# A change to a kernel

A Trainium2 kernel in Tile. Each change is traced through the code before it is run; then its result is given, and at the end why.

## The inputs

The reference program's inputs, by name, type and shape:

~~~text
x: float32 [6250, 128]
src: int32 [106250]
dst: int32 [106250]
edge_type_6: int32 [106250]
edge_weight: float32 [106250]
node_type_4: int32 [6250]
L0_gnn_Wk: float32 [4, 128, 128]
L0_gnn_Wq: float32 [4, 128, 128]
L0_gnn_Wv: float32 [4, 128, 128]
L0_gnn_Wa: float32 [4, 128, 128]
L0_gnn_rel_pri: float32 [8, 6]
L0_gnn_rel_att: float32 [8, 6, 16, 16]
L0_gnn_rel_msg: float32 [8, 6, 16, 16]
L0_gnn_skip: float32 [4]
L0_gnn_ln_gamma: float32 [128]
L0_gnn_ln_beta: float32 [128]
L1_gnn_W1: float32 [128, 128]
L1_gnn_b1: float32 [128]
L1_gnn_W2: float32 [128, 128]
L1_gnn_b2: float32 [128]
L1_gnn_W3: float32 [128, 128]
L1_gnn_b3: float32 [128]
L1_gnn_g1: float32 [128]
L1_gnn_be1: float32 [128]
L1_gnn_g2: float32 [128]
L1_gnn_be2: float32 [128]
L1_gnn_g3: float32 [128]
L1_gnn_be3: float32 [128]
~~~

## The kernel

This version passes the check below. Parts that the changes do not touch are left out, as marked.

~~~python
from contextlib import ExitStack
import concourse.bass as bass
import concourse.tile as tile
from concourse import mybir
from concourse.bass import ds
from concourse.masks import make_identity
from concourse._compat import with_exitstack
F32 = mybir.dt.float32
I32 = mybir.dt.int32
AF = mybir.ActivationFunctionType
ALU = mybir.AluOpType
AX = mybir.AxisListType
PSUM = bass.MemoryType.PSUM
DRAM = bass.MemoryType.DRAM
P = 128
H, D, R, T = 8, 16, 6, 4
SC = 15
SE = SC * P
HALO = 48
FRONT = 64
BIG = 1e30
NEG = -3.0e38
PADV = 16384.0
EPS = 1e-5
DC = 32
NODE = R * 2 * P + P
STRIDE = (R + 1) * 2 * P
AW = P + DC + 1
def cdiv(a, b):
    return -(-a // b)
class Gnn:
    def __init__(self, ctx, tc, a):
        self.ctx, self.tc, self.nc, self.a = ctx, tc, tc.nc, a
        self.N, self.E = a["x"].shape[0], a["src"].shape[0]
        assert a["x"].shape[1] == P
        self.NT = cdiv(self.N, P)
        self.NB = cdiv(self.N, 4 * P)
        self.NC = cdiv(self.E, P)
        self.CB = cdiv(self.NC, P)
        self.G = cdiv(self.NC, SC)
        self.NA = self.NT * P + P
    def dview(self, ap, off, dims):
        return bass.AP(tensor=ap.tensor, offset=ap.offset + off, ap=dims)
    def tile_rows(self, t):
        return min(P, self.N - t * P)
    def load_rows(self, eng, t, src, shift):
        n = self.E - shift
        full = n // P
        nb, r, rem = full // P, full % P, n % P
        if nb:
            eng.dma_start(t[:, 0:nb, :], self.dview(src, shift, [[P, P], [P * P, nb], [1, P]]))
        if r:
            eng.dma_start(t[0:r, nb, :], self.dview(src, shift + nb * P * P, [[P, r], [1, P]]))
        if rem:
            eng.dma_start(t[r:r + 1, nb, 0:rem], self.dview(src, shift + full * P, [[P, 1], [1, rem]]))
    def edges(self):
        nc, tc, a = self.nc, self.tc, self.a
        E, G, CB, NC = self.E, self.G, self.CB, self.NC
        W = CB * P
        keep = self.keep
        self.idxT = keep.tile([P, W], I32, name="idxT")
        self.srcT = keep.tile([P, W], I32, name="srcT")
        self.relT = keep.tile([P, W], F32, name="relT")
        self.ewT = keep.tile([P, W], F32, name="ewT")
        self.dstp = self.dram.tile([FRONT + W * P + FRONT], F32, name="dstp")
        self.basei = keep.tile([1, G], I32, name="basei")
        self.basepS = keep.tile([P, G], F32, name="basepS")
        self.flag = keep.tile([1, 1], I32, name="flag")
        with tc.tile_pool(name="eg", bufs=1) as sb, tc.tile_pool(name="egp", bufs=2, space=PSUM) as ps:
            def ints(src, shift, pad, nm, eng):
                ti = sb.tile([P, CB, P], I32, name=nm + "i", tag="ti", bufs=2)
                nc.vector.memset(ti, int(pad))
                self.load_rows(eng, ti, src, shift)
                tf = sb.tile([P, CB, P], F32, name=nm + "f")
                nc.vector.tensor_copy(tf, ti)
                return tf
# ... lines 77 to 79 left out
            wf = sb.tile([P, CB, P], F32, name="wf")
            nc.gpsimd.memset(wf, 0.0)
            self.load_rows(nc.scalar, wf, a["edge_weight"], 0)
            dS = sb.tile([P, CB, P], F32, name="dS")
            nc.vector.tensor_scalar(dS, d0, BIG, None, op0=ALU.mult)
            nc.sync.dma_start(self.dview(self.dstp, FRONT, [[P, P], [P * P, CB], [1, P]]), dS)
            fr = sb.tile([2, FRONT], F32, name="fr")
            nc.vector.memset(fr, -1e36)
            nc.sync.dma_start(self.dview(self.dstp, 0, [[FRONT + W * P, 2], [1, FRONT]]), fr)
            bl = sb.tile([1, 2, G], I32, name="bl")
            nc.scalar.dma_start(bl[:, 0, :], self.dview(a["dst"], 0, [[SE, 1], [SE, G]]))
            if G > 1:
                nc.scalar.dma_start(bl[:, 1, 0:G - 1], self.dview(a["dst"], SE - 1, [[SE, 1], [SE, G - 1]]))
            nc.scalar.dma_start(bl[:, 1, G - 1:G], self.dview(a["dst"], E - 1, [[SE, 1], [1, 1]]))
            nc.vector.tensor_copy(self.basei, bl[:, 0, :])
            bf = sb.tile([1, 2, G], F32, name="bf")
            nc.vector.tensor_copy(bf, bl)
            pb = ps.tile([P, G], F32, name="pb", tag="pb")
            nc.tensor.matmul(pb, self.ones[0:1, :], bf[:, 0, :], start=True, stop=True)
            base = sb.tile([P, G], F32, name="base")
            nc.vector.tensor_copy(base, pb)
            nc.vector.tensor_scalar(self.basepS, base, self.iotap, BIG, op0=ALU.add, op1=ALU.mult)
            fi = sb.tile([P, CB, P], F32, name="fi")
            nc.vector.scalar_tensor_tensor(fi, sf, float(R + 1), ef, op0=ALU.mult, op1=ALU.add)
            dT = sb.tile([P, W], F32, name="dT")
            for b in range(CB):
                pt = ps.tile([P, 4, P], F32, name="pt", tag="pt")
                for i, s in enumerate((fi, sf, d0, wf)):
                    nc.tensor.transpose(pt[:, i, :], s[:, b, :], self.ident)
                cs = slice(b * P, b * P + P)
# ... lines 110 to 114 left out
            nc.vector.tensor_tensor(
                self.relT[:, 0:gf * SC].rearrange("p (g c) -> p g c", c=SC),
                dT[:, 0:gf * SC].rearrange("p (g c) -> p g c", c=SC),
                base[:, 0:gf].unsqueeze(2).to_broadcast([P, gf, SC]), op=ALU.subtract)
            if gf * SC < W:
                rest = slice(gf * SC, W)
                nc.vector.tensor_scalar(self.relT[:, rest], dT[:, rest], base[:, G - 1:G], None, op0=ALU.subtract)
            d1 = ints(a["dst"], 1, PADV, "d1", nc.sync)
            dh = ints(a["dst"], HALO, 2 * PADV, "dh", nc.scalar)
            sl = sb.tile([P, 3], F32, name="sl")
            nc.vector.tensor_sub(d1, d1, d0)
            nc.vector.tensor_reduce(sl[:, 0:1], d1, axis=AX.XY, op=ALU.min)
            nc.vector.tensor_sub(dh, dh, d0)
            nc.vector.tensor_reduce(sl[:, 1:2], dh, axis=AX.XY, op=ALU.min)
            nc.vector.tensor_scalar(sl[:, 1:2], sl[:, 1:2], -1.0, None, op0=ALU.add)
            nc.vector.tensor_tensor(sl[:, 2:3], sl[:, 0:1], sl[:, 1:2], op=ALU.min)
            pf = ps.tile([1, P], F32, name="pf", tag="pb")
            nc.tensor.transpose(pf, sl[:, 2:3], self.ident)
            lo = sb.tile([1, 3 * G + P], F32, name="lo")
            nc.vector.tensor_copy(lo[:, 3 * G:], pf)
            nc.vector.tensor_sub(lo[:, 0:G], bf[:, 0, :], bf[:, 1, :])
            nc.vector.tensor_scalar(lo[:, 0:G], lo[:, 0:G], float(P - 1), None, op0=ALU.add)
            lim = sb.tile([1, G], F32, name="lim")
            for g in range(G):
                nc.gpsimd.memset(lim[:, g:g + 1], float(self.low(g)))
            nc.vector.tensor_sub(lo[:, G:2 * G], bf[:, 0, :], lim)
            nc.vector.tensor_scalar(lo[:, 2 * G:3 * G], bf[:, 0, :], -1.0, float(self.N - 1), op0=ALU.mult, op1=ALU.add)
            mn = sb.tile([1, 1], F32, name="mn")
            nc.vector.tensor_reduce(mn, lo, axis=AX.X, op=ALU.min)
            nc.vector.tensor_scalar(mn, mn, 0.0, None, op0=ALU.is_ge)
            nc.vector.tensor_copy(self.flag, mn)
    def low(self, g):
        return max(0, (SE * g * self.N) // self.E - 96)
    def consts(self):
        nc, tc, a = self.nc, self.tc, self.a
        N, NT = self.N, self.NT
        keep = self.keep
        self.ident = keep.tile([P, P], F32, name="ident")
        make_identity(nc, self.ident)
        self.ones = keep.tile([P, P], F32, name="ones")
        nc.vector.memset(self.ones, 1.0)
        ii = keep.tile([P, P], I32, name="ii")
        nc.gpsimd.iota(ii, pattern=[[1, P]], base=0, channel_multiplier=0)
        self.iota = keep.tile([P, P], F32, name="iota")
        nc.vector.tensor_copy(self.iota, ii)
        ip = keep.tile([P, 1], I32, name="ip")
        nc.gpsimd.iota(ip, pattern=[[0, 1]], base=0, channel_multiplier=1)
        self.iotap = keep.tile([P, 1], F32, name="iotap")
        nc.vector.tensor_copy(self.iotap, ip)
        self.Ex = keep.tile([H, P], F32, name="Ex")
        nc.vector.memset(self.Ex, 1.0)
        nc.gpsimd.affine_select(self.Ex, self.Ex, pattern=[[1, P]], compare_op=ALU.is_ge, fill=0.0, base=0, channel_multiplier=-D)
        nc.gpsimd.affine_select(self.Ex, self.Ex, pattern=[[-1, P]], compare_op=ALU.is_ge, fill=0.0, base=D - 1, channel_multiplier=D)
        self.Wa = keep.tile([P, T, P], F32, name="Wa")
        nc.scalar.dma_start(self.Wa, a["L0_gnn_Wa"].rearrange("t i o -> i t o"))
        self.gb = keep.tile([P, 2, P], F32, name="gb")
        nc.scalar.dma_start(self.gb[:, 0, :], a["L0_gnn_ln_gamma"].partition_broadcast(P))
        nc.scalar.dma_start(self.gb[:, 1, :], a["L0_gnn_ln_beta"].partition_broadcast(P))
        self.Wl = keep.tile([P, 3, P], F32, name="Wl")
        self.bn = keep.tile([P, 3, 3], F32, name="bn")
# ... lines 175 to 178 left out
        self.mg = keep.tile([P, NT, T], F32, name="mg")
        self.cx = keep.tile([P, NT], F32, name="cx")
        with tc.tile_pool(name="ct", bufs=1) as sb, tc.tile_pool(name="ctp", bufs=1, space=PSUM) as ps:
            ti = sb.tile([NT, P], I32, name="ti")
            nc.vector.memset(ti, T)
            f = N // P
            if f:
                nc.sync.dma_start(ti[0:f, :], self.dview(a["node_type_4"], 0, [[P, f], [1, P]]))
            if N % P:
                nc.sync.dma_start(ti[f:f + 1, 0:N % P], self.dview(a["node_type_4"], f * P, [[P, 1], [1, N % P]]))
            tf = sb.tile([NT, P], F32, name="tf")
            nc.vector.tensor_copy(tf, ti)
            pt = ps.tile([P, NT], F32, name="pt")
            nc.tensor.transpose(pt, tf, self.ident[0:NT, 0:NT])
            ntp = self.ntp = keep.tile([P, NT], F32, name="ntp")
            nc.vector.tensor_copy(ntp, pt)
            sk = sb.tile([P, T], F32, name="sk")
# ... lines 196 to 199 left out
            for k in range(T):
                nc.vector.tensor_scalar(self.mg[:, :, k], ntp, float(k), sk[:, k:k + 1], op0=ALU.is_equal, op1=ALU.mult)
            nc.vector.tensor_reduce(self.cx, self.mg, axis=AX.X, op=ALU.add)
            nc.vector.tensor_scalar(self.cx, self.cx, -1.0, 2.0, op0=ALU.mult, op1=ALU.add)
    def sort_nodes(self, sb, ps):
        nc = self.nc
        N, NT, NS = self.N, self.NT, self.NS
        M = sb.tile([P, T, NT], F32, name="M")
        for k in range(T):
            nc.vector.tensor_scalar(M[:, k, :], self.ntp, float(k), None, op0=ALU.is_equal)
        Ls = sb.tile([P, P], F32, name="Ls")
        nc.gpsimd.affine_select(Ls, self.ones, pattern=[[1, P]], compare_op=ALU.is_ge, fill=0.0, base=-1, channel_multiplier=-1)
        Mf = M.rearrange("p k t -> p (k t)")
        cnt = ps.tile([P, T * NT], F32, name="cnt", tag="s0")
        nc.tensor.matmul(cnt, self.ones, Mf, start=True, stop=True)
        pre = ps.tile([P, T * NT], F32, name="pre", tag="s1")
        nc.tensor.matmul(pre, Ls, Mf, start=True, stop=True)
        zz = sb.tile([P, T * NT], F32, name="zz")
        nc.vector.memset(zz, 0.0)
        C = sb.tile([P, T * NT], F32, name="C")
        nc.vector.tensor_tensor_scan(C, cnt, zz, 0.0, op0=ALU.add, op1=ALU.add)
        pos = sb.tile([P, T, NT], F32, name="pos")
# ... lines 222 to 224 left out
        A = sb.tile([P, T], F32, name="A")
        Dk = sb.tile([P, T], F32, name="Dk")
        nc.vector.memset(A, 0.0)
        nc.vector.memset(Dk, 0.0)
        ei = sb.tile([P, T], I32, name="ei")
        for k in range(1, T):
            e = C[:, k * NT - 1:k * NT]
            nc.vector.tensor_scalar(ei[:, k:k + 1], e, Dk[:, k - 1:k], float(P - 1), op0=ALU.add, op1=ALU.add)
            nc.vector.tensor_scalar(ei[:, k:k + 1], ei[:, k:k + 1], 7, 7, op0=ALU.arith_shift_right, op1=ALU.logical_shift_left)
            nc.vector.tensor_copy(A[:, k:k + 1], ei[:, k:k + 1])
# ... lines 235 to 237 left out
        pp = sb.tile([P, NT], F32, name="pp")
        nc.vector.tensor_reduce(pp, pos.rearrange("p k t -> p t k"), axis=AX.X, op=ALU.add)
        val = sb.tile([P, NT], F32, name="val")
        nc.vector.tensor_reduce(val, M.rearrange("p k t -> p t k"), axis=AX.X, op=ALU.add)
        pi = sb.tile([P, 3, NT], I32, name="pi")
        nc.vector.tensor_copy(pi[:, 0, :], pp)
        nc.vector.tensor_scalar(pi[:, 1, :], pi[:, 0, :], 7, None, op0=ALU.arith_shift_right)
        nc.vector.tensor_scalar(pi[:, 2, :], pi[:, 0, :], P - 1, None, op0=ALU.bitwise_and)
        hl = sb.tile([P, 2, NT], F32, name="hl")
        nc.vector.tensor_copy(hl, pi[:, 1:3, :])
        nc.vector.scalar_tensor_tensor(hl[:, 0, :], hl[:, 0, :], 1.0, val, op0=ALU.add, op1=ALU.mult)
        nc.vector.tensor_scalar(hl[:, 0, :], hl[:, 0, :], -1.0, None, op0=ALU.add)
        ni = sb.tile([P, NT], I32, name="ni")
        nc.gpsimd.iota(ni, pattern=[[P, NT]], base=0, channel_multiplier=1)
        nf = sb.tile([P, NT], F32, name="nf")
        nc.vector.tensor_copy(nf, ni)
        oh = sb.tile([P, NT, 2, NS], F32, name="oh")
        ol = sb.tile([P, NT, P], F32, name="ol")
        perm = ps.tile([P, 2 * NS], F32, name="perm", tag="s0")
        step = 13
        for t0 in range(0, NT, step):
            n = min(step, NT - t0)
            ts = slice(t0, t0 + n)
            nc.vector.tensor_tensor(oh[:, ts, 1, :], self.iota[:, 0:NS].unsqueeze(1).to_broadcast([P, n, NS]),
                                    hl[:, 0, ts].unsqueeze(2).to_broadcast([P, n, NS]), op=ALU.is_equal)
            nc.vector.tensor_tensor(oh[:, ts, 0, :], oh[:, ts, 1, :], nf[:, ts].unsqueeze(2).to_broadcast([P, n, NS]), op=ALU.mult)
            nc.vector.tensor_tensor(ol[:, ts, :], self.iota.unsqueeze(1).to_broadcast([P, n, P]),
                                    hl[:, 1, ts].unsqueeze(2).to_broadcast([P, n, P]), op=ALU.is_equal)
            for t in range(t0, t0 + n):
                nc.tensor.matmul(perm, ol[:, t, :], oh[:, t].rearrange("p a s -> p (a s)"), start=(t == 0), stop=(t == NT - 1))
        nc.vector.tensor_copy(self.permG, perm[:, 0:NS])
        tr = sb.tile([P, NS], F32, name="tr")
        nc.vector.tensor_scalar(tr, perm[:, NS:2 * NS], -float(self.NA), float(self.NA), op0=ALU.mult, op1=ALU.add)
        nc.vector.tensor_add(tr, tr, perm[:, 0:NS])
        nc.vector.tensor_copy(self.permS, tr)
        nc.vector.tensor_scalar(A, A, 1.0 / P, None, op0=ALU.mult)
        ty = sb.tile([1, NS], F32, name="ty")
        nc.vector.tensor_scalar(ty, self.iota[0:1, 0:NS], A[0:1, 1:2], None, op0=ALU.is_ge)
        for k in range(2, T):
            nc.vector.scalar_tensor_tensor(ty, self.iota[0:1, 0:NS], A[0:1, k:k + 1], ty, op0=ALU.is_ge, op1=ALU.add)
        nc.vector.tensor_scalar(ty, ty, float(NODE), None, op0=ALU.mult)
        nc.vector.tensor_copy(self.wofs, ty)
    def weights(self, sb, ps):
        nc, a = self.nc, self.a
        W3 = []
        for i, nm in enumerate(("Wk", "Wv")):
            w = sb.tile([P, T, P], F32, name="w" + nm)
            nc.sync.dma_start(w, a["L0_gnn_" + nm].rearrange("t i o -> i t o"))
            W3.append(w)
        wc = self.wc.rearrange("p (t c) -> p t c", c=NODE)
        nc.sync.dma_start(wc[:, :, R * 2 * P:], a["L0_gnn_Wq"].rearrange("t i o -> i t o"))
        BD = []
        for i, nm in enumerate(("rel_att", "rel_msg")):
            bd = sb.tile([P, R, P], F32, name="bd" + nm)
            nc.gpsimd.memset(bd, 0.0)
            for h in range(H):
                s = slice(h * D, h * D + D)
                nc.scalar.dma_start(bd[s, :, s], a["L0_gnn_" + nm][h].rearrange("r d o -> d r o"))
            BD.append(bd)
        pr = sb.tile([P, R], F32, name="pr")
        for h in range(H):
            nc.scalar.dma_start(pr[h * D:h * D + D, :], a["L0_gnn_rel_pri"][h].partition_broadcast(D))
        nc.vector.tensor_scalar(pr, pr, D ** -0.5, None, op0=ALU.mult)
        nc.vector.tensor_tensor(BD[0], BD[0], pr.unsqueeze(2).to_broadcast([P, R, P]), op=ALU.mult)
        wT = sb.tile([P, 2, T, P], F32, name="wT")
        for j in range(2):
            pw = ps.tile([P, T, P], F32, name="pw", tag="s1")
            for k in range(T):
                nc.tensor.transpose(pw[:, k, :], W3[j][:, k, :], self.ident)
            nc.scalar.copy(wT[:, j], pw)
        for k in range(T):
            for j in range(2):
                for hf in range(2):
                    pw = ps.tile([P, 3, P], F32, name="pw2", tag="w", bufs=3)
                    nc.tensor.matmul(pw.rearrange("p r f -> p (r f)"), wT[:, j, k, :],
                                     BD[j][:, 3 * hf:3 * hf + 3, :].rearrange("p r f -> p (r f)"), start=True, stop=True)
                    o = wc[:, k, 0:R * 2 * P].rearrange("p (r j f) -> p r j f", j=2, f=P)[:, 3 * hf:3 * hf + 3, j, :]
                    nc.scalar.copy(o, pw)
    def nodes(self):
        nc, tc, a = self.nc, self.tc, self.a
        N, NT, NB = self.N, self.NT, self.NB
        self.NS = NS = (N + T * (P - 1)) // P
        self.node = self.dram.tile([(self.NA + 1) * STRIDE], F32, name="node")
        rows = self.NA + 1
        self.node_rows = self.dview(self.node, 0, [[STRIDE, rows], [1, STRIDE]])
        self.kv = self.dview(self.node, 0, [[2 * P, rows * (R + 1)], [1, 2 * P]])
        self.qt = self.dview(self.node, R * 2 * P, [[STRIDE, rows], [1, P]])
        with tc.tile_pool(name="nw", bufs=1) as wb:
            self.permG = wb.tile([P, NS], I32, name="permG")
            self.permS = wb.tile([P, NS], I32, name="permS")
            self.wofs = wb.tile([1, NS], I32, name="wofs")
            self.wc = wb.tile([P, T * NODE], F32, name="wc")
            with tc.tile_pool(name="ns", bufs=1) as sb, tc.tile_pool(name="nsp", bufs=1, space=PSUM) as ps:
                self.sort_nodes(sb, ps)
                self.weights(sb, ps)
                zq = sb.tile([P, STRIDE], F32, name="zq")
                nc.vector.memset(zq, 0.0)
                n0 = N
                while n0 < rows:
                    n = min(P, rows - n0)
                    nc.sync.dma_start(self.dview(self.node, n0 * STRIDE, [[STRIDE, n], [1, STRIDE]]), zq[0:n, :])
                    n0 += n
            self.edges()
            with tc.tile_pool(name="nd", bufs=3) as sb, tc.tile_pool(name="ndp", bufs=2, space=PSUM) as ps:
                last = None
                rowt = []
                for i in range(6):
                    row = sb.tile([P, STRIDE], F32, name=f"row{i}", tag=f"row{i}", bufs=1)
                    nc.gpsimd.memset(row[:, NODE:], 0.0)
                    rowt.append(row)
                xst, xTt = {}, {}
                def fetch(s):
                    if s < NS:
                        xs = xst[s] = sb.tile([P, P], F32, name="xs", tag="xs", bufs=8)
                        nc.gpsimd.indirect_dma_start(out=xs, out_offset=None, in_=a["x"],
                                                     in_offset=bass.IndirectOffsetOnAxis(ap=self.permG[:, s:s + 1], axis=0))
                def turn(s):
                    if s < NS:
                        px = ps.tile([P, P], F32, name="px", tag="px")
                        nc.tensor.transpose(px, xst.pop(s), self.ident)
                        xT = xTt[s] = sb.tile([P, P], F32, name="xT", tag="xT")
                        nc.vector.tensor_copy(xT, px)
                for s in range(6):
                    fetch(s)
                turn(0)
                for s in range(NS):
                    fetch(s + 6)
                    turn(s + 1)
                    xT = xTt.pop(s)
                    with ExitStack() as es:
                        if last is not None:
                            es.enter_context(tc.issue_after(last.ins))
                        wo = nc.tensor.value_load(self.wofs[0:1, s:s + 1], min_val=0, max_val=(T - 1) * NODE)
                    row = rowt[s % 6]
                    for i in range(4):
                        w = 4 * P if i < 3 else P
                        pr = ps.tile([P, 4 * P], F32, name="prow", tag="prow", bufs=4)
                        last = nc.tensor.matmul(pr[:, 0:w], xT, self.wc[:, ds(wo + i * 4 * P, w)], start=True, stop=True)
                        o = row[:, i * 4 * P:i * 4 * P + w]
                        if i == 1 or (i == 2 and s % 2):
                            nc.vector.tensor_copy(o, pr[:, 0:w])
                        else:
                            nc.scalar.copy(o, pr[:, 0:w])
                    nc.gpsimd.indirect_dma_start(out=self.node_rows, out_offset=bass.IndirectOffsetOnAxis(ap=self.permS[:, s:s + 1], axis=0),
                                                 in_=row, in_offset=None)
    def rsqrt(self, pool, out, v, shape, tag):
        nc = self.nc
        pr = shape[0]
        ti = pool.tile([P] + shape[1:], I32, name=tag + "i", tag=tag + "i")[0:pr]
        t = pool.tile([P] + shape[1:], F32, name=tag + "t", tag=tag + "t")[0:pr]
        nc.vector.tensor_scalar(ti, v.bitcast(I32), 1, None, op0=ALU.logical_shift_right)
        nc.vector.tensor_scalar(out.bitcast(I32), ti, -1.0, float(0x5F3759DF), op0=ALU.mult, op1=ALU.add)
        for c in (3.0, 12.0, 768.0):
            nc.vector.tensor_mul(t, out, out)
            nc.vector.tensor_mul(t, t, v)
            nc.vector.scalar_tensor_tensor(out, t, -c, out, op0=ALU.add, op1=ALU.mult)
        nc.vector.tensor_scalar(out, out, -1.0 / 8192, None, op0=ALU.mult)
    def aggr(self, pool, mv, src, n, tag):
        nc = self.nc
        for i in range(n):
            st = pool.tile([P, 6], F32, name=tag + "st", tag=tag + "st")
            nc.vector.bn_stats(st, src[:, i, :])
            nc.vector.bn_aggr(mv[:, i, :], st)
    def norm(self, pool, out, src, n, tag):
        nc = self.nc
        mv = pool.tile([P, 4, 2], F32, name=tag + "mv", tag=tag + "mv")
        self.aggr(pool, mv, src, n, tag)
        v = pool.tile([P, 4], F32, name=tag + "v", tag=tag + "v")
        r = pool.tile([P, 4], F32, name=tag + "r", tag=tag + "r")
        nc.vector.tensor_scalar(v[:, 0:n], mv[:, 0:n, 1], EPS, None, op0=ALU.add)
        self.rsqrt(pool, r[:, 0:n], v[:, 0:n], [P, 4][0:1] + [n], tag)
        b = pool.tile([P, 4], F32, name=tag + "b", tag=tag + "b")
        nc.vector.scalar_tensor_tensor(b[:, 0:n], mv[:, 0:n, 0], -1.0, r[:, 0:n], op0=ALU.mult, op1=ALU.mult)
        for i in range(n):
            nc.scalar.activation(out[:, i, :], src[:, i, :], AF.Identity, bias=b[:, i:i + 1], scale=r[:, i:i + 1])
    def epilogue(self, b, sb, ps):
        nc, a = self.nc, self.a
        N = self.N
# ... lines 416 to 422 left out
        xr = sb.tile([P, 4, P], F32, name="exr", tag="exr")
# ... lines 424 to 428 left out
        rd = sb.tile([H, 4 * P], F32, name="rd", tag="rd")
        nc.vector.tensor_scalar(rd[:, 0:cols], self.den[0:H, cs], 1e-9, None, op0=ALU.max)
        nc.vector.reciprocal(rd[:, 0:cols], rd[:, 0:cols])
        pe = ps.tile([P, 4 * P], F32, name="pe", tag="ep")
        nc.tensor.matmul(pe[:, 0:cols], self.Ex, rd[:, 0:cols], start=True, stop=True)
        hT = sb.tile([P, 4 * P], F32, name="hT", tag="hT")
        nc.vector.tensor_mul(hT[:, 0:cols], self.agg[:, cs], pe[:, 0:cols])
        dg = self.den[DC:DC + 1, cs]
        dq = sb.tile([P, 4 * P], F32, name="dq", tag="dq")[DC:DC + 1, 0:cols]
        dr = sb.tile([P, 4 * P], F32, name="dr", tag="dr")[DC:DC + 1, 0:cols]
        dp = sb.tile([P, 4 * P], F32, name="dp", tag="dp")[DC:DC + 1, 0:cols]
        di = sb.tile([P, 4 * P], I32, name="di", tag="di")[DC:DC + 1, 0:cols]
        nc.vector.tensor_scalar(dg, dg, 1.0, None, op0=ALU.add)
        nc.vector.tensor_scalar(dq, dg, 1e-30, None, op0=ALU.max)
        nc.vector.tensor_scalar(di, dq.bitcast(I32), 1, None, op0=ALU.logical_shift_right)
        nc.vector.tensor_scalar(dr.bitcast(I32), di, -1.0, float(0x5F3759DF), op0=ALU.mult, op1=ALU.add)
        for _ in range(3):
            nc.vector.tensor_mul(dp, dr, dr)
# ... lines 447 to 450 left out
        pd = ps.tile([P, 4], F32, name="pd", tag="ep")
        for i in range(k):
            nc.tensor.matmul(pd[:, i:i + 1], self.den[DC:DC + 1, n0 + i * P:n0 + i * P + P], self.ones[DC:DC + 1, 0:1], start=True, stop=True)
        dc = sb.tile([P, 4], F32, name="dc", tag="dc")
        nc.vector.tensor_copy(dc[:, 0:k], pd[:, 0:k])
        y = sb.tile([P, 4, P], F32, name="y", tag="y")
        for i, t in enumerate(tl):
            po = ps.tile([P, T, P], F32, name="po", tag="ep")
# ... lines 459 to 462 left out
        z = sb.tile([P, 4, P], F32, name="z", tag="z")
# ... lines 464 to 469 left out
        x1 = sb.tile([P, 4, P], F32, name="x1", tag="x1")
        self.norm(sb, x1, z, k, "n2")
        hs = sb.tile([P, 4, P], F32, name="hs", tag="hs")
# ... lines 473 to 476 left out
        ph = ps.tile([P, 4 * P], F32, name="ph", tag="ep")
        for i in range(k):
            nc.tensor.transpose(ph[:, i * P:i * P + P], hs[:, i, :], self.ident)
        nc.scalar.copy(self.agg[:, cs], ph[:, 0:cols])
    def store_rows(self, eng, dram, n0, t, nn):
        nf = nn // P
        if nf:
            eng.dma_start(dram[n0:n0 + nf * P, :].rearrange("(t p) f -> p t f", p=P), t[:, 0:nf, :])
        if nn % P:
            eng.dma_start(dram[n0 + nf * P:n0 + nn, :], t[0:nn % P, nf, :])
    def base_at(self, eng, g, after):
        with ExitStack() as s:
            if after is not None:
                s.enter_context(self.tc.issue_after(after.ins))
            return eng.value_load(self.basei[0:1, g:g + 1], min_val=0, max_val=self.N - 1)
    def attention_fast(self):
        nc, tc = self.nc, self.tc
        G = self.G
        nc.vector.memset(self.agg, 0.0)
        nc.gpsimd.memset(self.den, 0.0)
        with tc.tile_pool(name="at", bufs=2) as sb, tc.tile_pool(name="ep", bufs=1) as eb, \
                tc.tile_pool(name="atp", bufs=1, space=PSUM) as ps, tc.tile_pool(name="epp", bufs=2, space=PSUM) as eps:
            ub = []
            for i in range(2):
                u = eb.tile([P, AW], F32, name=f"u{i}", tag=f"u{i}")
                nc.vector.memset(u[:, P + H:P + DC], 0.0)
                ub.append(u)
            st = {}
            def load(g):
                nch = min(SC, self.NC - g * SC)
                kv = sb.tile([P, SC, 2 * P], F32, name="kvt", tag="kvt", bufs=3)
                for c in range(nch):
                    col = g * SC + c
                    nc.gpsimd.indirect_dma_start(
                        out=kv[:, c, :], out_offset=None, in_=self.kv,
                        in_offset=bass.IndirectOffsetOnAxis(ap=self.idxT[:, col:col + 1], axis=0))
                bq = self.base_at(nc.sync, g, st.get("dma"))
                qw = sb.tile([P, P], F32, name="qw", tag="qw", bufs=3)
                nc.sync.dma_start(qw, self.qt[ds(bq, P), :])
                dbc = sb.tile([P, SE], F32, name="dbc", tag="dbc")
                ne = nch * P
                nc.scalar.dma_start(dbc[:, 0:ne], self.dstp[FRONT + g * SE:FRONT + g * SE + ne].partition_broadcast(P))
                dh = sb.tile([SC * H, P + 2 * HALO + 2], F32, name="dh", tag="dh", bufs=3)
                st["dma"] = nc.sync.dma_start(dh[0:nch * H, :], self.dview(self.dstp, FRONT + g * SE - HALO - 1, [[P, nch], [0, H], [1, P + 2 * HALO + 2]]))
                st[g] = dict(nch=nch, kv=kv, qw=qw, dbc=dbc, dh=dh)
            def scores(g):
                s = st[g]
                nch, ne = s["nch"], s["nch"] * P
                ST = s["dbc"]
                nc.vector.tensor_scalar(ST[:, 0:ne], s["dbc"][:, 0:ne], self.basepS[:, g:g + 1], None, op0=ALU.is_equal)
                pr = sb.tile([P, SC, P], F32, name="prod", tag="prod", bufs=1)
                for c0 in range(0, nch, 4):
                    k = min(4, nch - c0)
                    pq = ps.tile([P, 4, P], F32, name="pqe", tag="pqe", bufs=2)
# ... lines 531 to 533 left out
                ax = sb.tile([P, SC + 2, H], F32, name="ax", tag="ax", bufs=3)
                nc.vector.tensor_reduce(ax[:, 1:1 + nch, :], pr[:, 0:nch, :].rearrange("p c (h d) -> p c h d", d=D), axis=AX.X, op=ALU.add)
                if g == 0:
                    nc.gpsimd.memset(ax[:, 0, :], 0.0)
                else:
                    pa = st[g - 1]["ax"]
                    nc.scalar.copy(ax[:, 0, :], pa[:, SC, :])
                    nc.scalar.copy(pa[:, SC + 1, :], ax[:, 1, :])
                if g == G - 1:
                    nc.gpsimd.memset(ax[:, nch + 1, :], 0.0)
                s["ax"] = ax
            def gather(g):
                s = st[g]
                nch = s["nch"]
                rows = nch * H
                ax, dh = s["ax"], s["dh"]
                L = P + 2 * HALO
                pa = ps.tile([SC * H, L], F32, name="pa", tag="pa")
                nc.tensor.matmul(pa[0:rows, 0:HALO], ax[:, 0:nch, :].rearrange("p c h -> p (c h)"), self.ident[:, P - HALO:P], start=True, stop=True)
                nc.tensor.transpose(pa[0:rows, HALO:HALO + P], ax[:, 1:nch + 1, :].rearrange("p c h -> p (c h)"), self.ident)
                nc.tensor.matmul(pa[0:rows, HALO + P:L], ax[:, 2:nch + 2, :].rearrange("p c h -> p (c h)"), self.ident[:, 0:HALO], start=True, stop=True)
                dd = sb.tile([SC * H, L + 1], F32, name="dd", tag="dd")
                nc.vector.tensor_sub(dd[0:rows, :], dh[0:rows, 0:L + 1], dh[0:rows, 1:L + 2])
                fw = sb.tile([SC * H, L], F32, name="fw", tag="fw")
                nc.vector.tensor_tensor_scan(fw[0:rows, :], dd[0:rows, 0:L], pa[0:rows, :], NEG, op0=ALU.add, op1=ALU.max)
                bw = sb.tile([SC * H, P + HALO], F32, name="bw", tag="bw")
                nc.vector.tensor_tensor_scan(bw[0:rows, ::-1], dd[0:rows, HALO + 1:L + 1][:, ::-1], fw[0:rows, HALO:L][:, ::-1], NEG, op0=ALU.add, op1=ALU.max)
                pT = sb.tile([SC * H, P], F32, name="pT", tag="pT")
                nc.vector.tensor_sub(pT[0:rows, :], pa[0:rows, HALO:HALO + P], bw[0:rows, 0:P])
                nc.scalar.activation(pT[0:rows, :], pT[0:rows, :], AF.Exp)
                pp = ps.tile([P, SC * H], F32, name="pp", tag="pp")
                nc.tensor.transpose(pp[:, 0:rows], pT[0:rows, :], self.ident[0:rows, 0:rows])
                W = P + H + 1
                PM = sb.tile([P, SC, W], F32, name="PM", tag="PM")
                p3 = pp[:, 0:rows].rearrange("p (c h) -> p c h", h=H)
                nc.scalar.copy(PM[:, 0:nch, P:P + H], p3)
                nc.scalar.copy(PM[:, 0:nch, P + H], self.ewT[:, g * SC:g * SC + nch])
# ... lines 571 to 574 left out
                S = sb.tile([P, SC, P], F32, name="S", tag="S", bufs=1)
                last = nc.vector.tensor_tensor(S[:, 0:nch, :], self.iota.unsqueeze(1).to_broadcast([P, nch, P]),
                                        self.relT[:, g * SC:g * SC + nch].unsqueeze(2).to_broadcast([P, nch, P]), op=ALU.is_equal)
                pu = ps.tile([P, W], F32, name="pu", tag="pu")
# ... lines 579 to 583 left out
                put = ps.tile([P, 2, P], F32, name="put", tag="put")
# ... lines 585 to 601 left out
    def conv_fast(self, tab, sb, ps):
        nc = self.nc
        for g in range(self.G):
            nch = min(SC, self.NC - g * SC)
            hg = sb.tile([P, SC, P], F32, name="hg", tag="hg", bufs=4)
            for c in range(nch):
                col = g * SC + c
                nc.gpsimd.indirect_dma_start(
                    out=hg[:, c, :], out_offset=None, in_=tab,
                    in_offset=bass.IndirectOffsetOnAxis(ap=self.srcT[:, col:col + 1], axis=0))
            S = sb.tile([P, SC, P], F32, name="Sw", tag="Sw")
            for c in range(nch):
                col = g * SC + c
                last = nc.vector.tensor_scalar(S[:, c, :], self.iota, self.relT[:, col:col + 1], self.ewT[:, col:col + 1], op0=ALU.is_equal, op1=ALU.mult)
            pu = ps.tile([P, P], F32, name="pcu", tag="pcu", bufs=2)
            for c in range(nch):
# ... lines 618 to 620 left out
    def conv_layers(self, conv):
        nc, tc, a = self.nc, self.tc, self.a
        N, NB, NT = self.N, self.NB, self.NT
        with tc.tile_pool(name="cv", bufs=2) as sb, tc.tile_pool(name="cvk", bufs=1) as kb, \
                tc.tile_pool(name="cvp", bufs=2, space=PSUM) as ps:
            dinv = kb.tile([P, NT * P], F32, name="dinv")
            for b in range(NB):
                n0, n1 = b * 4 * P, min((b + 1) * 4 * P, NT * P)
                pd = ps.tile([P, 4 * P], F32, name="pdv", tag="pb")
                nc.tensor.matmul(pd[:, 0:n1 - n0], self.ones[DC:DC + 1, :], self.den[DC:DC + 1, n0:n1], start=True, stop=True)
                nc.scalar.copy(dinv[:, n0:n1], pd[:, 0:n1 - n0])
            yT = kb.tile([P, NT * P], F32, name="yT")
            for l in range(3):
                conv(self.tabs[l], sb, ps)
                st = kb.tile([P, NB, 6], F32, name="bst", tag="bst")
                for b in range(NB):
                    n0, n1 = b * 4 * P, min((b + 1) * 4 * P, N)
                    w = n1 - n0
                    z = sb.tile([P, 4 * P], F32, name="cz", tag="cz")
                    nc.vector.tensor_mul(z[:, 0:w], self.agg[:, n0:n1], dinv[:, n0:n1])
                    py = ps.tile([P, 4 * P], F32, name="py", tag="pb")
# ... lines 642 to 644 left out
                mv = sb.tile([P, 2], F32, name="bmv", tag="bmv")
                nc.vector.bn_aggr(mv, st)
                v = sb.tile([P, 1], F32, name="bv", tag="bv")
                r = sb.tile([P, 1], F32, name="br", tag="br")
# ... lines 649 to 651 left out
                sh = sb.tile([P, 1], F32, name="bsh", tag="bsh")
                nc.vector.tensor_mul(sh, mv[:, 0:1], r)
                nc.vector.tensor_sub(sh, self.bn[:, l, 2:3], sh)
                for b in range(NB):
# ... lines 656 to 660 left out
                    ht = sb.tile([P, 4 * P], F32, name="ht", tag="ht", bufs=3)
# ... lines 662 to 666 left out
                    pt = ps.tile([P, 4, P], F32, name="ptt", tag="pt")
# ... lines 668 to 671 left out
                    rows = sb.tile([P, 4, P], F32, name="rows", tag="rows", bufs=3)
                    if l < 2:
                        if nf:
                            nc.scalar.copy(rows[:, 0:nf, :], pt[:, 0:nf, :])
                        if rem:
                            nc.scalar.copy(rows[0:rem, nf, :], pt[0:rem, nf, :])
                        self.store_rows(nc.sync, self.tabs[l + 1], n0, rows, nn)
                    else:
                        x1 = sb.tile([P, 4, P], F32, name="fx1", tag="fx1", bufs=3)
                        if nf:
                            nc.sync.dma_start(x1[:, 0:nf, :], self.x1d[n0:n0 + nf * P, :].rearrange("(t p) f -> p t f", p=P))
                            nc.vector.tensor_add(rows[:, 0:nf, :], x1[:, 0:nf, :], pt[:, 0:nf, :])
                        if rem:
                            nc.vector.memset(rows[:, nf, :], 0.0)
                            nc.sync.dma_start(x1[0:rem, nf, :], self.x1d[n0 + nf * P:n1, :])
                            nc.vector.tensor_add(rows[0:rem, nf, :], x1[0:rem, nf, :], pt[0:rem, nf, :])
                        o = sb.tile([P, 4, P], F32, name="fo", tag="fo", bufs=3)
                        self.norm(sb, o, rows, k, "nf")
                        self.store_rows(nc.sync, a["out"], n0, o, nn)
    def chunk_eq(self, sb, ps, dcol):
        nc = self.nc
        pe = ps.tile([P, P], F32, name="peq", tag="peq")
        nc.tensor.transpose(pe, dcol.to_broadcast([P, P]), self.ident)
        eq = sb.tile([P, P], F32, name="eq", tag="eq")
        nc.vector.tensor_scalar(eq, pe, dcol, None, op0=ALU.is_equal)
        return eq
    def column(self, sb, src, i, dt, nm):
        t = sb.tile([P, 1], dt, name=nm, tag=nm)
        self.nc.vector.tensor_copy(t, src[:, ds(i, 1)])
        return t
    def rows_at(self, sb, tab, idx, w, nm):
        t = sb.tile([P, w], F32, name=nm, tag=nm)
        self.nc.gpsimd.indirect_dma_start(out=t, out_offset=None, in_=tab,
                                          in_offset=bass.IndirectOffsetOnAxis(ap=idx, axis=0))
        return t
    def rows_to(self, tab, idx, t):
        self.nc.gpsimd.indirect_dma_start(out=tab, out_offset=bass.IndirectOffsetOnAxis(ap=idx, axis=0), in_=t, in_offset=None)
    def dst_any(self, sb):
        nc, tc = self.nc, self.tc
        W = self.CB * P
        df = sb.tile([P, W], F32, name="dfT")
        with tc.tile_pool(name="da", bufs=1) as tb, tc.tile_pool(name="dap", bufs=2, space=PSUM) as ps:
            ti = tb.tile([P, self.CB, P], I32, name="dai")
            nc.vector.memset(ti, self.N)
            self.load_rows(nc.sync, ti, self.a["dst"], 0)
            tf = tb.tile([P, self.CB, P], F32, name="daf")
            nc.vector.tensor_copy(tf, ti)
            for b in range(self.CB):
                pt = ps.tile([P, P], F32, name="dpt", tag="dpt")
# ... lines 721 to 723 left out
    def attention_any(self):
        nc, tc = self.nc, self.tc
        NC, NT = self.NC, self.NT
        NR = NT * P + P
        mx = self.dram.tile([NR, H], F32, name="mx")
        av = self.dram.tile([NC * P, H], F32, name="av")
        acc = self.dram.tile([NR, AW], F32, name="acc")
        nc.vector.memset(self.agg, 0.0)
        nc.vector.memset(self.den, 0.0)
        with tc.tile_pool(name="an", bufs=1) as sb, tc.tile_pool(name="anp", bufs=1, space=PSUM) as ps:
            df = self.df
            ini = sb.tile([P, H], F32, name="ini")
            nc.vector.memset(ini, NEG)
            z = sb.tile([P, AW], F32, name="zac")
# ... lines 738 to 741 left out
            with tc.For_i(0, NC, 1) as i:
                ic = self.column(sb, self.idxT, i, I32, "ic")
                dc = self.column(sb, df, i, F32, "dcf")
                di = sb.tile([P, 1], I32, name="dci")
                nc.vector.tensor_copy(di, dc)
                kv = self.rows_at(sb, self.kv, ic, 2 * P, "akv")
                qi = sb.tile([P, 1], I32, name="qci")
                nc.vector.tensor_scalar(qi, dc, float(R + 1), float(R), op0=ALU.mult, op1=ALU.add)
                q = self.rows_at(sb, self.kv, qi, 2 * P, "aq")
                pr = sb.tile([P, P], F32, name="apr")
                nc.vector.tensor_mul(pr, kv[:, 0:P], q[:, 0:P])
                av_t = sb.tile([P, H], F32, name="avt")
                nc.vector.tensor_reduce(av_t, pr.rearrange("p (h d) -> p h d", d=D), axis=AX.X, op=ALU.add)
                nc.sync.dma_start(av[ds(i * P, P), :], av_t)
                eq = self.chunk_eq(sb, ps, dc)
                ng = sb.tile([P, P], F32, name="ang")
                nc.vector.tensor_scalar(ng, eq, -1.0, -NEG, op0=ALU.add, op1=ALU.mult)
                m = sb.tile([P, H], F32, name="am")
                for h in range(H):
                    pa = ps.tile([P, P], F32, name="apa", tag="apa", bufs=2)
                    nc.tensor.transpose(pa, av_t[:, h:h + 1].to_broadcast([P, P]), self.ident)
                    sel = sb.tile([P, P], F32, name="asel", tag="asel", bufs=2)
                    nc.vector.tensor_tensor(sel, pa, eq, op=ALU.mult)
                    nc.vector.tensor_tensor(sel, sel, ng, op=ALU.add)
                    nc.vector.tensor_reduce(m[:, h:h + 1], sel, axis=AX.X, op=ALU.max)
                old = self.rows_at(sb, mx, di, H, "amo")
                nc.vector.tensor_tensor(m, m, old, op=ALU.max)
                self.rows_to(mx, di, m)
            with tc.For_i(0, NC, 1) as i:
                ic = self.column(sb, self.idxT, i, I32, "ic")
                dc = self.column(sb, df, i, F32, "dcf")
                ew = self.column(sb, self.ewT, i, F32, "ewc")
                di = sb.tile([P, 1], I32, name="dci")
                nc.vector.tensor_copy(di, dc)
                kv = self.rows_at(sb, self.kv, ic, 2 * P, "akv")
                av_t = sb.tile([P, H], F32, name="avt")
                nc.sync.dma_start(av_t, av[ds(i * P, P), :])
                m = self.rows_at(sb, mx, di, H, "amo")
                pm = sb.tile([P, AW], F32, name="apm")
# ... lines 781 to 788 left out
                pu = ps.tile([P, AW], F32, name="apu")
# ... lines 790 to 793 left out
            for t in range(NT):
                r = sb.tile([P, AW], F32, name="arow", tag="arow", bufs=2)
                nc.sync.dma_start(r, acc[t * P:t * P + P, :])
                pt = ps.tile([P, 2, P], F32, name="apt", tag="apt", bufs=2)
# ... lines 798 to 801 left out
        with tc.tile_pool(name="ep", bufs=1) as eb, tc.tile_pool(name="epp", bufs=2, space=PSUM) as eps:
            for b in range(self.NB):
                self.epilogue(b, eb, eps)
    def conv_any(self, tab, sb, ps):
        nc, tc = self.nc, self.tc
        NT = self.NT
        acc = self.dram.tile([NT * P + P, P], F32, name="cacc", tag="cacc", bufs=1)
        with tc.tile_pool(name="ca", bufs=1) as tb, tc.tile_pool(name="cap", bufs=1, space=PSUM) as tp:
            df = self.df
            for t in range(NT + 1):
                r = tb.tile([P, P], F32, name="crow", tag="crow", bufs=2)
# ... lines 813 to 818 left out
            with tc.For_i(0, self.NC, 1) as i:
                sc = self.column(tb, self.srcT, i, I32, "csc")
                dc = self.column(tb, df, i, F32, "cdc")
                ew = self.column(tb, self.ewT, i, F32, "cew")
                di = tb.tile([P, 1], I32, name="cdi")
                nc.vector.tensor_copy(di, dc)
                hg = self.rows_at(tb, tab, sc, P, "chg")
                eq = self.chunk_eq(tb, tp, dc)
                nc.vector.tensor_scalar(eq, eq, ew, None, op0=ALU.mult)
                pu = tp.tile([P, P], F32, name="ccu")
# ... lines 829 to 832 left out
            for t in range(NT):
                r = tb.tile([P, P], F32, name="crow", tag="crow", bufs=2)
                nc.sync.dma_start(r, acc[t * P:t * P + P, :])
                pt = tp.tile([P, P], F32, name="cpt", tag="cpt", bufs=2)
                nc.tensor.transpose(pt, r, self.ident)
                nc.vector.tensor_copy(self.agg[:, t * P:t * P + P], pt)
    def build(self):
        ctx, tc, nc = self.ctx, self.tc, self.nc
        self.keep = ctx.enter_context(tc.tile_pool(name="keep", bufs=1))
        self.dram = ctx.enter_context(tc.tile_pool(name="dram", bufs=1, space=DRAM))
        self.agg = self.keep.tile([P, self.NA], F32, name="agg")
        self.den = self.keep.tile([DC + 1, self.NA], F32, name="den")
        self.x1d = self.dram.tile([self.N, P], F32, name="x1d")
        self.tabs = []
        for l in range(3):
            self.tabs.append(self.dram.tile([self.N, P], F32, name=f"tab{l}"))
# ... lines 849 to 854 left out
        with cmp.Else(), tc.tile_pool(name="dk", bufs=1) as dk:
# ... lines 856 to 859 left out
def tile_gnn(ctx: ExitStack, tc: tile.TileContext, a):
    Gnn(ctx, tc, a).build()
_INS = ['x', 'src', 'dst', 'edge_type_6', 'edge_weight', 'node_type_4',
# ... lines 863 to 866 left out
def kernel(**inputs):
# ... lines 868 to 874 left out
    for name in _INS:
        v = _np.ascontiguousarray(inputs[name])
        arrays[f"in_{name}_dram"] = v
        args[name] = nc.dram_tensor(f"in_{name}_dram", v.shape, _mybir.dt.from_np(v.dtype), kind="ExternalInput").ap()
    args["out"] = nc.dram_tensor("out_0_dram", args["x"].shape, F32, kind="ExternalOutput").ap()
# ... lines 880 to 884 left out
~~~

## The check

Each version is built for the chip and then run in the instruction-level simulator with its race detector on. The run must end, and the outputs must be finite and agree with the reference within bounds. A version can fail by a data race, a semaphore race, a deadlock, NaN or inf, wrong values, a read of memory that it has not written, or a refusal by the build. The simulator fills memory that was never written with NaN and refuses most reads of bytes that still belong to an earlier tile. Tile gives a tile its slot at its first write; tiles of one tag take their slots in the order in which the code first writes them, while other ready work may be reordered; a deadlock over slots is found when the kernel is built.

## Change 1, to the kernel above

~~~diff
--- before.py
+++ after.py
@@ -345,7 +345,7 @@
                     row = sb.tile([P, STRIDE], F32, name=f"row{i}", tag=f"row{i}", bufs=1)
                     nc.gpsimd.memset(row[:, NODE:], 0.0)
                     rowt.append(row)
-                xst, xTt = {}, {}
+                xst, xTt, scs = {}, {}, []
                 def fetch(s):
                     if s < NS:
                         xs = xst[s] = sb.tile([P, P], F32, name="xs", tag="xs", bufs=8)
@@ -378,8 +378,11 @@
                             nc.vector.tensor_copy(o, pr[:, 0:w])
                         else:
                             nc.scalar.copy(o, pr[:, 0:w])
-                    nc.gpsimd.indirect_dma_start(out=self.node_rows, out_offset=bass.IndirectOffsetOnAxis(ap=self.permS[:, s:s + 1], axis=0),
-                                                 in_=row, in_offset=None)
+                    sc = nc.gpsimd.indirect_dma_start(out=self.node_rows, out_offset=bass.IndirectOffsetOnAxis(ap=self.permS[:, s:s + 1], axis=0),
+                                                      in_=row, in_offset=None)
+                    for o in scs:
+                        tc.declare_no_dep(sc.ins, o.ins, reason="each node's row is written once")
+                    scs.append(sc)
     def rsqrt(self, pool, out, v, shape, tag):
         nc = self.nc
         pr = shape[0]
~~~

### Trace

1. Hunk one adds the Python list `scs` beside `xst, xTt`; no memory. Hunk two names each scatter `sc`, calls `tc.declare_no_dep(sc.ins, o.ins, ...)` against every earlier scatter and appends it. Buffers touched: DRAM `node` through `node_rows`, the six `row` tiles, `permS`. No pool tag, shape, PSUM bank or operand changes.

2. Operands first. The scatter has the same `out`, offset AP, `in_` and queue as before. `scs` is empty at s = 0, so no pair is declared; at s = 1 one pair, (1, 0); at s = 7 seven pairs; at s = NS-1, NS-1 pairs. The loop variable `o` reuses the name of the copy's output AP, yet `o` is assigned again at the top of each `for i in range(4)` trip. No stale name reaches an instruction.

3. What ordered the scatters before? All write `out=self.node_rows`, the whole table `[[STRIDE, rows], [1, STRIDE]]`, with rows known only at run time. By access pattern every two overlap, so Tile gave each a write-after-write wait on the one before. The change takes exactly those waits away.

4. Is the SBUF source still safe? Scatter 0 reads `rowt[0]`; slot 6 writes `rowt[0]` again through `nc.scalar.copy` and `nc.vector.tensor_copy`. That write-after-read pair is a copy against a scatter and is not declared away. Scatter 6 needs those copies, so it follows scatter 0. Scatters 0 to 5 use six different rows and have no such chain. Source closed; up to six scatters may be open together.

5. Does the queue order them instead? All come from `nc.gpsimd`, which is SWDGE. The Trainium skill's page on DMA bandwidth and descriptors says that two DMAs through one engine and queue are not ordered in their writes, and that nothing orders DMAs over the 16 engines; only the completion semaphore does. So scatters s and s+1 have unordered writes.

6. Are the written rows disjoint, as the reason claims? The index is built by `tensor_scalar(tr, perm[:, NS:2 * NS], -float(self.NA), float(self.NA), ...)` and `tensor_add(tr, tr, perm[:, 0:NS])`. With a node in the slot the second half of `perm` is 1, so tr = -NA + NA + node = node. With no node both halves are 0, so tr = NA. Real nodes go to distinct rows, but every pad lane of every slot goes to row NA. "Each node's row is written once" holds for nodes and says nothing of row NA.

7. How many pad lanes exist? NS = (N + 4·127) // 128, so NS·128 ≥ N + 508 - 127, giving at least 381 pads. One slot holds 128 lanes, so at least three slots contain pads. Example with assumed N = 1000 and 250 per type: NS = 1508 // 128 = 11; each type takes two slots of 128 and 122 nodes, so slots 1, 3, 5 and 7 have six pads each, and slots 8, 9 and 10 are all pads. Scatters 8, 9 and 10 read rows 2, 3 and 4, share no source tile, and all write row NA. The placement lines of `pos` are partly left out, but the zero-match formula for tr is printed.

8. Could larger types separate the pads by six slots? Where the four tails use fewer pads than the total, at least one whole slot at the end is empty, and the slot before it is empty too or normally a tail of the last type. Only tails that together take all the pads, or a last tail with no pads before a single empty slot, can avoid this. So two neighbouring writes to row NA are the ordinary case.

9. Does the collision change values? `qw` starts at most at N-1 and covers 128 rows, ending at N+126 ≤ NA-2 or NA-1, so that path never reads row NA. Pad lanes have `permG` = 0 and carry finite projections of x[0]. Values should survive; the unordered overlapping writes remain.

10. Do later readers still wait for every scatter? The gathers through `self.kv` and the `qt` load depend on writes to `node`. If the tracker relied on the chain through the last scatter, the earlier ones would lose their cover; the printed lines do not settle this. It could only add another race. The zero fill of rows N to NA by `nc.sync` is not in `scs`, so its order stays.

11. Weighing: shapes, slots and source tiles hold. The fault met first is two scatters, less than six slots apart, both writing `node` row NA with the wait between them withdrawn and no other order on the queue. The forecast is a data race on DRAM; the doubt left is whether the detector accepts the declaration or the shared scatter queue.

Verdict before the run: it fails with a data race (chance of passing: 27 in 100).

### Result

The version failed with a data race.

~~~text
RaceCondition: Single-core race (core 0)
WRITE(node_135) without proper synchronization with prior op WRITE(node_135) that updates DMASW6_49 to 208, but this WRITE only waited on DMASW6_49 >= 192. Both are SDMA packets (numbered per (queue, engine) ring, over the whole run, in the order their producers registered them): prior is packets on SWDGE queue 0 (qPoolDynamic) engines 0,1,2,3,4,5,6,7,8,9,10,11,12,13,14,15 (#102 on engine 0); current is packets on SWDGE queue 0 (qPoolDynamic) engines 0,1,2,3,4,5,6,7,8,9,10,11,12,13,14,15 (#103 on engine 0): the two DMAs spray these bytes over their engines differently (or the simulator does no [cut]
Prior Instruction I-2258 :  PL DMACopy wait:S[Activation_49]>=161 out=[dt.float32@node_135_set:[[1792, 6401], [1, 1792]]] in=[dt.float32@row2_611_set:[[1792, 128], [1, 1792]], dt.int32@permS_140_set+50:[[52, 128], [1, 1]], R[Pool_last_index_2256]] queue=qPoolDynamic mode=Copy oob_is_err=True cce_op=AluOpType.bypass single_packet=False ant_dge_precooked=False  update:S[DMASW6_49]+=16
Current Instruction I-2282 :  PL DMACopy wait:S[Activation_49]>=163 out=[dt.float32@node_135_set:[[1792, 6401], [1, 1792]]] in=[dt.float32@row3_613_set:[[1792, 128], [1, 1792]], dt.int32@permS_140_set+51:[[52, 128], [1, 1]], R[Pool_last_index_2280]] queue=qPoolDynamic mode=Copy oob_is_err=True cce_op=AluOpType.bypass single_packet=False ant_dge_precooked=False  update:S[DMASW7_49]+=16
~~~

## Trying a fix

Steps 6 to 8 found it. The sources row2 and row3 and offsets permS+50 and permS+51 name slots 50 and 51 of 52; both write row 6400 of 6401. The second waits for 192 on DMASW6, not 208. Each slot needs its own pad row.

~~~diff
--- before.py
+++ after.py
@@ -268,5 +268,6 @@
         nc.vector.tensor_copy(self.permG, perm[:, 0:NS])
         tr = sb.tile([P, NS], F32, name="tr")
-        nc.vector.tensor_scalar(tr, perm[:, NS:2 * NS], -float(self.NA), float(self.NA), op0=ALU.mult, op1=ALU.add)
+        nc.vector.tensor_scalar(tr, perm[:, NS:2 * NS], -1.0, 1.0, op0=ALU.mult, op1=ALU.add)
+        nc.vector.scalar_tensor_tensor(tr, self.iota[:, 0:NS], float(self.NA), tr, op0=ALU.add, op1=ALU.mult)
         nc.vector.tensor_add(tr, tr, perm[:, 0:NS])
         nc.vector.tensor_copy(self.permS, tr)
@@ -318,6 +319,6 @@
         N, NT, NB = self.N, self.NT, self.NB
         self.NS = NS = (N + T * (P - 1)) // P
-        self.node = self.dram.tile([(self.NA + 1) * STRIDE], F32, name="node")
-        rows = self.NA + 1
+        rows = self.NA + NS
+        self.node = self.dram.tile([rows * STRIDE], F32, name="node")
         self.node_rows = self.dview(self.node, 0, [[STRIDE, rows], [1, STRIDE]])
         self.kv = self.dview(self.node, 0, [[2 * P, rows * (R + 1)], [1, 2 * P]])
~~~

A pad lane of slot s now writes row NA + s, at most NA + NS - 1, the last row; node rows stay unique, so no two scatters share bytes. The table grows from 6401 to 6452 rows, those from row N on still zero-filled before the loop. Pad lanes within one slot share a row, as before. The main risk is step 10: a later gather may wait for only the last scatter, a fault the first one could have hidden. Chance of passing: 75 in 100.

The patched version passed the check.

The run confirms that one pad row per slot removes the race while every `declare_no_dep` stays; that nothing reads stale rows was checked in the simulator, not on a chip. The patch cures the fault and adds no order. It gives up DRAM for 51 more rows of `node` and their zero fill. Lanes without a node within one slot still share a row, as before. The later-reader risk in the forecast did not show. The message prints the whole table as each scatter's output, so that slots 50 and 51 both write row 6400 is inferred from the index formula and borne out by the passing patch; part of the placement code is left out.

## Why change 1 failed

The rule comes from the Trainium skill's DMA page: two DMAs on one engine or queue have unordered writes, and the completion semaphore is what orders them. Before the change Tile's write-after-write wait stood between neighbouring scatters. On a chip the writes are unordered too, but whether anything reads the shared row depends on the left-out pad index of `idxT`, so harm is unclear.

The trace in hindsight. The forecast of a data race was right. Steps 5 to 7 decided it, and they hold. The assumed N = 1000 example recounts correctly: 11 slots, six pads in each tail, slots 8 to 10 empty.

Step 9's "Values should survive" is reasoned from `qw` and from the finite values of the pad lanes; `kv` also spans row NA, and its pad index is left out, so that remains a guess.

The result settles step 11's doubt: the detector took neither the declaration nor the shared queue as an order. Step 10's doubt about later readers is answered only in the simulator, since the patched version keeps the declarations and passes.

To carry over. When a change declares scatters independent because each real index is written once, work out the index that padding lanes receive. A shared dump row makes the declaration false, and sharing the GpSimd queue does not order those writes.
